# A change to a kernel

A Trainium2 kernel in raw Bass. Each change is traced through the code before it is run; then its result is given, and at the end why.

## The inputs

From the reference program:

~~~python
kernel_name = 'mk_metaformer_d2_conv_nchw128_r4_c515b0'
~~~

The reference program's inputs, by name, type and shape:

~~~text
x: float32 [4, 32, 28, 28]
L0_conv_w_shift1: float32 [32, 32, 1, 1]
L0_conv_w_add1: float32 [32, 32, 1, 1]
L0_conv_bn1_gamma: float32 [32]
L0_conv_bn1_beta: float32 [32]
L0_conv_bn1_mean: float32 [32]
L0_conv_bn1_var: float32 [32]
L0_conv_w_shift2: float32 [32, 32, 3, 3]
L0_conv_w_add2: float32 [32, 32, 3, 3]
L0_conv_bn2_gamma: float32 [32]
L0_conv_bn2_beta: float32 [32]
L0_conv_bn2_mean: float32 [32]
L0_conv_bn2_var: float32 [32]
L0_ffn_ffn_w1: float32 [33, 19, 32, 128]
L0_ffn_ffn_b1: float32 [33, 19, 128]
L0_ffn_ffn_w2: float32 [33, 19, 128, 32]
L0_ffn_ffn_b2: float32 [33, 19, 32]
L0_ffn_wq: float32 [33, 19, 32, 32]
L0_ffn_wk: float32 [33, 19, 32, 32]
L0_ffn_wv: float32 [33, 19, 32, 32]
L0_ffn_wo: float32 [33, 19, 32, 32]
L0_ffn_attn_mask: bool [33, 19]
L0_ffn_ffn_mask: bool [33, 19]
L1_conv_w1: float32 [32, 32, 3, 3]
L1_conv_b1: float32 [32]
L1_conv_w2: float32 [32, 32, 3, 3]
L1_conv_b2: float32 [32]
L1_conv_s_in: float32 [1]
L1_conv_s_a1: float32 [1]
L1_conv_s_a2: float32 [1]
L1_ffn_sigma: float32 [16]
L1_ffn_phi: float32 [1024, 16]
L1_ffn_M_u: float32 [4, 3, 32, 32]
L1_ffn_M_phi_plus: float32 [4, 16, 32, 32]
L1_ffn_M_phi_minus: float32 [4, 16, 32, 32]
L1_ffn_log_weights: float32 [4]
L1_ffn_gumbel: float32 [4]
~~~

## The kernel

This version passes the check below. Parts that the changes do not touch are left out, as marked.

~~~python
from contextlib import ExitStack, contextmanager
import concourse.bass as bass
from concourse import mybir
F32 = mybir.dt.float32
BF16 = mybir.dt.bfloat16
I32 = mybir.dt.int32
U32 = mybir.dt.uint32
U8 = mybir.dt.uint8
ALU = mybir.AluOpType
ACT = mybir.ActivationFunctionType
AX = mybir.AxisListType
ds = bass.ds
P = 128
NIMG, C, SIDE = 4, 32, 28
T = SIDE * SIDE
QU = T // 4
HT = T // 2
HROWS = SIDE // 2
PS_ = SIDE + 2
PADF = 904
NB, NOPS, HID = 33, 19, 128
STEPS = (3, 4, 3)
OPW = 1024
QT, NQ = 112, 7
NK = 16
NPH = T // 2
LE, LO = NPH + 127, NPH + 128
MAGIC = 12582912.0
SCALE = float(C) ** -0.5
SEGS = [(0, 49, 3), (49, 98, 2), (98, 196, 1), (196, 392, 0)]
PC = dict(g=0, be=2, mu=4, va=6, cb=8, sc=10, lw=13, gu=17, sg=21, n=25)
_c, CC = 0, {}
# ... lines 33 to 35 left out
    CC[_n] = _c
    _c += _w
CC["n"] = _c
def on_scalar(c8, cg):
    return (c8 + 2 * cg) % 8 in (0, 3, 6) or (c8, cg) == (5, 0)
RG = 3
DVE_BY = [0]
ACT_BY = [0]
# ... lines 44 to 47 left out
KINDS = ((2, 0, 0, 1, 0, 0, 1), (0, 2, 1, 0, 1, 0, 1), (1, 0, 1, 2, 0, 1, 0), (0, 1, 1, 0, 2, 1, 0))
def _row_plan():
    units = []
    for cg in range(4):
        on_act = [c8 for c8 in range(8) if on_scalar(c8, cg)]
        on_dve = [c8 for c8 in range(8) if not on_scalar(c8, cg)]
        acts = [(c8, (dw,)) for dw in range(3) for c8 in on_act]
        pairs = [(c8, (0, 1)) for c8 in on_dve[:3]]
        ones = [(c8, (2,)) for c8 in on_dve[:3]] + [(c8, (dw,)) for dw in range(3) for c8 in on_dve[3:]]
        units.append([(acts, ones, pairs)[KINDS[cg][p % 7]].pop(0) for p in range(21)])
    return [[units[cg][p] for cg in range(4)] for p in range(21)]
PLAN = _row_plan()
GROUPS = len(PLAN)
assert GROUPS % RG == 0
DVE_ROW = [0]
ACT_ROW = [0]
# ... lines 64 to 67 left out
PAIRS = sum(len(_u[1]) == 2 for _units in PLAN for _u in _units)
@contextmanager
def active_steps(e, code):
    assert STEPS[0] * STEPS[1] * STEPS[2] >= NB
    with e.Fori(0, STEPS[0]):
        with e.If(e.snap(code, min_val=0, max_val=4 * NB + 7) > 0):
            with e.Fori(0, STEPS[1]):
                with e.If(e.snap(code, min_val=0, max_val=4 * NB + 7) > 0):
                    with e.Fori(0, STEPS[2]):
                        c = e.snap(code, min_val=0, max_val=4 * NB + 7)
                        with e.If(c > 0):
                            yield c
                        e.nop()
                e.nop()
        e.nop()
def build(nc, x, par, con, ws1, wa1c, wa1r, ws2, wa2c, wa2r, amt, fmt, fwa, fwb, aw,
          cw1, cw2, phe, pho, mpp, mpm, mu, out):
    with ExitStack() as ctx:
        def sb(name, shape, dt=F32):
            return ctx.enter_context(nc.sbuf_tensor(name, shape, dt))
        def sem(name):
            return ctx.enter_context(nc.semaphore(name))
        PS = ctx.enter_context(nc.psum_tensor("PS", [P, 8, 512], F32))
        X = sb("X", [P, T]); XN = sb("XN", [P, T]); XC = sb("XC", [P, T]); SQ = sb("SQ", [P, T])
        SD = sb("SD", [P, T]); RS = sb("RS", [P, T]); SDC = sb("SDC", [P, QU]); RSC = sb("RSC", [P, QU]); Y1 = sb("Y1", [P, T])
# ... lines 93 to 95 left out
        RING = arena[:, 0:4 * RG * T].rearrange("p (n t) -> p n t", n=4 * RG)
        SCR = arena[:, :].rearrange("p (n t) -> p n t", n=2 * NQ)
        HIDT = arena[:, 0:4 * T].rearrange("p (n t) -> p n t", n=8)
        UEV = arena[:, 0:4 * T].rearrange("p (n t) -> p n t", n=8)
        HE = sb("HE", [P, NK, NPH]); HO = sb("HO", [P, NK, NPH + 1])
        QZ = sb("QZ", [P, 4, T])
        PAR = sb("PAR", [P, PC["n"]]); CON = sb("CON", [P, CC["n"]])
        WS1 = sb("WS1", [P, P]); WA1 = sb("WA1", [P, C]); WA1R = sb("WA1R", [P, C])
        WS2 = sb("WS2", [P, 9, P]); WA2 = sb("WA2", [P, 9 * C]); WA2R = sb("WA2R", [P, 9 * C])
        BN = sb("BN", [P, 24])
        AMT = sb("AMT", [P, NOPS * NB], U8); FMT = sb("FMT", [P, NOPS * NB], U8)
        AMF = XC[:, 0:NOPS * NB]; KEYT = sb("KEYT", [P, NOPS * NB])
        LOOK = sb("LOOK", [P, NOPS * NB]); NEXT = sb("NEXT", [P, NOPS]); CAND = sb("CAND", [P, NOPS]); MX8 = sb("MX8", [P, 8])
        KMAX = sb("KMAX", [P, 1]); PREV = sb("PREV", [P, 1])
        KINT = sb("KINT", [P, 1], I32); PINT = sb("PINT", [P, 1], I32)
        W1R = sb("W1R", [P, HID + 1]); W1B = sb("W1B", [P, 4, HID]); W2S = sb("W2S", [P, C + 1])
        B1S = W2S[:, C:C + 1]; B2S = W1R[:, HID:HID + 1]
        W4R = sb("W4R", [P, 4, C]); W4B = sb("W4B", [P, 4, P])
        VT = sb("VT", [P, NQ, P]); SMX = sb("SMX", [P, NQ])
        KEYS = Y1; TOP = SD
        AE = [X, XN, XC, SQ]
        CW1 = sb("CW1", [P, 9 * P]); CW2 = sb("CW2", [P, 9 * P])
        CQ1 = sb("CQ1", [P, 9 * P], BF16); CQ2 = sb("CQ2", [P, 9 * P], BF16)
        XQP = H1P[:, 0:PADF // 2].bitcast(BF16); HQP = H1P[:, PADF // 2:PADF].bitcast(BF16)
        WMX = sb("WMX", [P, 2]); WRW = sb("WRW", [P, 2]); QS = sb("QS", [P, 24])
        MPP = sb("MPP", [P, 4, P]); MPM = sb("MPM", [P, 4, P]); MSC = sb("MSC", [P, 4, P])
        ASEG = sb("ASEG", [P, 2, 4, P]); MUR = sb("MUR", [P, 4, 96]); MUS = sb("MUS", [P, 4, 96])
        MUB = sb("MUB", [P, 12, P]); WSM = sb("WSM", [P, 48]); WIX = sb("WIX", [P, 8], U32)
        UT = WS2[:, 0:8, :]
        XS9 = RS
        UPZ = CW1[:, 0:2 + 1024]
        URV = CW2[:, 0:1024]
        def con_(name, w=None, rows=P):
            a = CC[name]
            return CON[0:rows, a:a + (w or P)]
        def par_(name, i=0, w=1):
            return PAR[:, PC[name] + i:PC[name] + i + w]
        def half(ap, h):
            return ap[:, h * HT:(h + 1) * HT]
        def quarter(ap, q):
            return ap[:, q * QU:(q + 1) * QU]
        def rows(ap, h, dh=0, dw=0):
            v = ap[:, 0:PS_ * PS_].rearrange("p (a b) -> p a b", a=PS_)
            return v[:, h * HROWS + dh:h * HROWS + dh + HROWS, dw:dw + SIDE]
        def bank(b, w=HT, rows_=slice(0, P)):
            return PS[rows_, b, 0:w]
        def score_banks(b, j):
            return 0 if b and j == 0 else 2 * ((j + 1) % 2)
        def window(dh, dw):
            return Y2P[:, ds(dh * PS_ + dw, SIDE * PS_)].rearrange("p (a b) -> p a b", b=PS_)[:, :, 0:SIDE]
        def grid(ap):
            return ap.rearrange("p (a b) -> p a b", b=SIDE)
        SEL = {True: con_("sel1", 256).rearrange("p (c m) -> p c m", c=8),
               False: con_("sel2", 256).rearrange("p (c m) -> p c m", c=8)}
        s = {n: sem(n) for n in (
            "sp_woke x_in par_in con_in wa1_in w_a_in sum_in mask_in ws2_in cw_in strip_in mst_in "
            "ln_mean ln_cent ln_sq ln_var ln_sd ln_rs ln_bc ln_out con_head "
            "bn_sd bn_ready bn_chain pads zeroed c1_done y1_ready ring_free dve_unit pair_part act_unit adder_init adder_done "
            "h1_ready c2_done y2_ready xs9_ready xs9_chain h2_ready perm_done x1_tmp x1_ready "
            "key_chain key_ready row_done decided "
            "ffn_wa ffn_wb att_w ffn_diag ffn_h1 hid_act hid_dve ffn_out ffn_h att_diag wo_diag att_proj keys_done qz_act qz_dve v_proj v_done "
            "st_done score_cp top_step top_tr smax_done mrow_done less_max exp_done pv_done ae_done att_den att_rs att_bc att_wo att_num att_h "
            "wmx_part wmx_rows wmx_row wmx_bc wmx_all q_sc q_chain cq_chain cq_done x2_ready q_xin cc_done cv_relu cv_q x3_ready "
            "wexp w_soft w_chain sg_ready d_chain d_ready ar_done ut_done ut_ready urv_ready u_done uev_act uev_dve mix_done y_ready stored"
        ).split()}
# ... lines 161 to 163 left out
        def _(sp):
            sp.dma_start(X[:, :], x).then_inc(s["x_in"], 16)
            sp.dma_start(PAR[:, :], par).then_inc(s["par_in"], 16)
            sp.dma_start(WS1[:, :], ws1).then_inc(s["wa1_in"], 16)
            sp.dma_start(WA1[:, :], wa1c).then_inc(s["wa1_in"], 16)
            sp.dma_start(WA1R[:, :], wa1r).then_inc(s["sum_in"], 16)
            sp.dma_start(WA2R[:, :], wa2r).then_inc(s["sum_in"], 16)
            sp.dma_start(WS2[:, :, :], ws2).then_inc(s["ws2_in"], 16)
            sp.dma_start(WA2[:, :], wa2c).then_inc(s["w_a_in"], 16)
            sp.dma_start(AMT[0:1, :], amt).then_inc(s["mask_in"], 16)
            sp.dma_start(FMT[0:1, :], fmt).then_inc(s["mask_in"], 16)
            sp.dma_start(MPP[:, :, :], mpp).then_inc(s["mst_in"], 16)
            sp.dma_start(MPM[:, :, :], mpm).then_inc(s["mst_in"], 16)
            for b in range(NIMG):
                sp.dma_start(MUR[32 * b:32 * b + 32, :, :], mu).then_inc(s["mst_in"], 16)
            sp.dma_start(CW1[:, :], cw1).then_inc(s["cw_in"], 16)
            sp.dma_start(CW2[:, :], cw2).then_inc(s["cw_in"], 16)
            sp.dma_start(HE[:, :, :], bass.AP(phe.tensor, 0, [[1, P], [LE, NK], [1, NPH]])).then_inc(s["strip_in"], 16)
            sp.dma_start(HO[:, :, :], bass.AP(pho.tensor, 0, [[1, P], [LO, NK], [1, NPH + 1]])).then_inc(s["strip_in"], 16)
            sp.wait_ge(s["decided"], 1)
            code = sp.alloc_register("sp_code"); which = sp.alloc_register("sp_which")
            raw = sp.alloc_register("sp_raw")
            sp.load(raw, KINT[0:1, 0:1], bass_reorder=False)
            sp.reg_mov(code, sp.snap(raw) & (OPW - 1))
            chosen = sp.alloc_register("sp_chosen")
            sp.reg_mov(chosen, 1)
            with active_steps(sp, code) as c:
                op = NOPS - (sp.snap(raw, min_val=0, max_val=(NOPS + 1) * OPW - 1) >> OPW.bit_length() - 1)
                sp.reg_mov(which, (NB - (c >> 2)) * NOPS + op)
                w = sp.snap(which, min_val=0, max_val=NB * NOPS - 1)
                with sp.If((c & 1) > 0):
                    sp.dma_start(W4R[:, :, :].rearrange("p i m -> p (i m)"),
                                 aw[ds(w, 1), :, :].broadcast_to([NIMG, C, 4 * C])).then_inc(s["att_w"], 16)
                    sp.nop()
                with sp.If((c & 2) > 0):
                    sp.dma_start(W1R[:, :],
                                 fwa[ds(w, 1), :, :].broadcast_to([NIMG, C, HID + 1])).then_inc(s["ffn_wa"], 16)
                    sp.dma_start(W2S[:, :], fwb[ds(w, 1), :, :].rearrange("a h d -> (a h) d")).then_inc(s["ffn_wb"], 16)
                    sp.nop()
                n = sp.snap(chosen, min_val=1, max_val=NB)
                sp.wait_ge(s["decided"], n + 1)
                sp.sem_inc(s["sp_woke"], 1)
                sp.reg_add(chosen, chosen, 1)
                sp.load(raw, KINT[0:1, 0:1], bass_reorder=False)
                sp.reg_mov(code, sp.snap(raw) & (OPW - 1))
            sp.wait_ge(s["y_ready"], 2)
            sp.dma_start(out, Y1[:, :]).then_inc(s["stored"], 16)
            sp.wait_ge(s["stored"], 16)
# ... lines 212 to 224 left out
            def link(ins):
                nonlocal chain
                chain += 1
                ins.then_inc(s["d_chain"], 1)
                g.wait_ge(s["d_chain"], chain)
# ... lines 230 to 252 left out
            def qlink(ins):
                nonlocal cq
                cq += 1
                ins.then_inc(s["cq_chain"], 1)
                g.wait_ge(s["cq_chain"], cq)
# ... lines 258 to 273 left out
            g.tensor_tensor(xs, hs[:, 0:SIDE, :], hs[:, 1:1 + SIDE, :], ALU.add).then_inc(s["xs9_chain"], 1)
            g.wait_ge(s["xs9_chain"], 3)
            g.tensor_tensor(xs, xs, hs[:, 2:2 + SIDE, :], ALU.add).then_inc(s["xs9_ready"], 1)
        @block.scalar
        def _(a):
            def norm(k, eps):
                for h in range(2):
                    a.wait_ge(s["ln_cent"], 2 * k + h + 1)
                    a.activation(half(SQ, h), half(XC, h), ACT.Square).then_inc(s["ln_sq"], 1)
                a.wait_ge(s["ln_var"], k + 1)
                a.activation(SDC[:, :], bank(2, QU), ACT.Sqrt, bias=con_(eps, 1)).then_inc(s["ln_sd"], 1)
            a.wait_ge(s["w_chain"], 2)
            a.activation(WSM[:, 8:12], WSM[:, 4:8], ACT.Exp, accum_out=WSM[:, 12:13]).then_inc(s["wexp"], 1)
            a.wait_ge(s["par_in"], 16)
            a.wait_ge(s["con_head"], 16)
            a.activation(BN[:, 0:2], par_("va", 0, 2), ACT.Sqrt, bias=con_("eps5", 1)).then_inc(s["bn_sd"], 1)
            a.activation(WSM[:, 36:40], par_("sg", 0, 4), ACT.Sqrt).then_inc(s["sg_ready"], 1)
            a.wait_ge(s["sg_ready"], 1)
# ... lines 292 to 332 left out
            with active_steps(a, code) as c:
                with a.If((c & 1) > 0):
                    k = a.snap(na, min_val=0, max_val=NB)
                    a.wait_ge(s["att_proj"], k * 4 + 2)
                    for b in range(2):
                        q = slice(32 * b, 32 * b + 32)
                        a.activation(QZ[q, b, :].rearrange("p (h t) -> p h t", h=2), PS[q, 4:6, 0:HT],
                                     ACT.Copy).then_inc(s["qz_act"], 1)
                    def exponential(b, j):
                        a.wait_ge(s["less_max"], k * 28 + (NQ * b + j + 1))
                        tile = SCR[0:QT, NQ * (b % 2) + j, :]
                        a.activation(tile, tile, ACT.Exp, scale=SCALE).then_inc(s["exp_done"], 1)
                    def sums_out(b):
                        a.wait_ge(s["pv_done"], k * 16 + (4 * b + 4))
                        a.activation(AE[b][:, :].rearrange("p (h t) -> p h t", h=2), PS[:, 6:8, 0:HT],
                                     ACT.Copy).then_inc(s["ae_done"], 1)
                    for b in range(NIMG + 1):
                        for j in range(NQ):
                            if b < NIMG:
                                u = NQ * b + j
                                a.wait_ge(s["st_done"], k * 28 + (u + 1))
                                if b >= 2:
                                    a.wait_ge(s["pv_done"], k * 16 + (4 * (b - 2) + j // 2 + 1))
                                pr = score_banks(b, j)
                                a.activation(SCR[0:QT, NQ * (b % 2) + j, :].rearrange("p (h t) -> p h t", h=2),
                                             PS[0:QT, pr:pr + 2, 0:HT], ACT.Copy).then_inc(s["score_cp"], 1)
                            if b >= 2 and j == 0:
                                exponential(b - 2, NQ - 1)
# ... lines 361 to 366 left out
                    exponential(NIMG - 1, NQ - 1)
                    sums_out(NIMG - 1)
                    for h in range(2):
                        a.wait_ge(s["att_wo"], k * 2 + (h + 1))
                        a.activation(half(RS, h), bank(h), ACT.Copy).then_inc(s["att_num"], 1)
                    a.reg_add(na, na, 1)
                with a.If((c & 2) > 0):
                    k = a.snap(nf, min_val=0, max_val=NB)
                    a.wait_ge(s["ffn_wa"], k * 16 + 16)
                    a.wait_ge(s["ffn_wb"], k * 16 + 16)
                    for u in range(0, 8, 2):
                        a.wait_ge(s["ffn_h1"], k * 8 + (u + 1))
                        a.activation(HIDT[:, u, :], bank(u % 4), ACT.Relu, bias=B1S).then_inc(s["hid_act"], 1)
                    a.wait_ge(s["ffn_out"], k * 2 + 1)
                    a.activation(half(H, 0), bank(4), ACT.Identity, bias=B2S).then_inc(s["ffn_h"], 1)
                    a.reg_add(nf, nf, 1)
                n = a.snap(chosen, min_val=1, max_val=NB)
                a.wait_ge(s["decided"], n + 1)
                a.reg_add(chosen, chosen, 1)
                a.load(code, KINT[0:1, 0:1], bass_reorder=False)
# ... lines 387 to 408 left out
        def _(v):
            nln = 0
            def norm(k, src, dst, dst_free=None):
                for h in range(2):
                    v.wait_ge(s["ln_mean"], 2 * k + h + 1)
                    v.tensor_tensor(half(XC, h), half(src, h), bank(h), ALU.subtract).then_inc(s["ln_cent"], 1)
                v.wait_ge(s["ln_sd"], k + 1)
                v.reciprocal(RSC[:, :], SDC[:, :]).then_inc(s["ln_rs"], 1)
                for h in range(2):
                    v.wait_ge(s["ln_bc"], 2 * k + h + 1)
                    v.tensor_tensor(dst(h), half(XC, h), bank(h), ALU.mult).then_inc(s["ln_out"], 1)
            nw = 0
            def wl(ins):
                nonlocal nw
                nw += 1
                ins.then_inc(s["w_chain"], 1)
                v.wait_ge(s["w_chain"], nw)
# ... lines 426 to 445 left out
            def bl(ins):
                nonlocal nb
                nb += 1
                ins.then_inc(s["bn_chain"], 1)
                v.wait_ge(s["bn_chain"], nb)
# ... lines 451 to 475 left out
            def kl(ins):
                nonlocal nk
                nk += 1
                ins.then_inc(s["key_chain"], 1)
                v.wait_ge(s["key_chain"], nk)
# ... lines 481 to 492 left out
            def look_ahead():
                v.tensor_tensor(lk, b4, PREV[0:1, :].unsqueeze(2).to_broadcast([1, NOPS, NB]), ALU.is_lt)
                v.drain()
                v.tensor_tensor(lk, lk, kt, ALU.mult)
                v.drain()
                v.tensor_reduce(NEXT[0:1, :], lk, AX.X, ALU.max)
                v.drain()
                v.tensor_tensor(NEXT[0:1, :], NEXT[0:1, :], con_("opw", NOPS, 1), ALU.add)
                v.drain()
            def past():
                v.tensor_single_scalar(PINT[0:1, :], KINT[0:1, :], OPW - 4, ALU.bitwise_and)
                v.drain()
                v.tensor_copy(PREV[0:1, :], PINT[0:1, :])
                v.drain()
# ... lines 507 to 520 left out
            def ql(ins):
                nonlocal nq
                nq += 1
                ins.then_inc(s["q_chain"], 1)
                v.wait_ge(s["q_chain"], nq)
# ... lines 526 to 570 left out
            def decide(count):
                v.wait_ge(s["row_done"], count)
                row = PS[0:1, 6, 0:NOPS]
                v.tensor_reduce(KMAX[0:1, :], row, AX.X, ALU.max)
                v.drain()
                v.scalar_tensor_tensor(CAND[0:1, :], row, KMAX[0:1, :], NEXT[0:1, :], ALU.is_equal, ALU.mult)
                v.drain()
                v.tensor_reduce(KMAX[0:1, :], CAND[0:1, :], AX.X, ALU.max)
                v.drain()
                v.tensor_copy(KINT[0:1, :], KMAX[0:1, :]).then_inc(s["decided"], 1)
                v.drain()
            decide(1)
            code = v.alloc_register("v_code"); na = v.alloc_register("v_na"); nf = v.alloc_register("v_nf")
            v.wait_ge(s["decided"], 1)
            v.load(code, KINT[0:1, 0:1], bass_reorder=False)
            v.reg_mov(code, v.snap(code) & (OPW - 1))
# ... lines 587 to 589 left out
            with active_steps(v, code) as c:
                past()
                look_ahead()
                with v.If((c & 1) > 0):
                    k = v.snap(na, min_val=0, max_val=NB)
                    v.wait_ge(s["att_w"], k * 16 + 16)
                    for b in range(NIMG):
                        q = slice(32 * b, 32 * b + 32)
                        v.tensor_copy(W4B[q, 0:3, q], W4R[q, 0:3, :]).then_inc(s["att_diag"], 1)
                    v.tensor_copy(W4B[0:64, 3, 0:C], W4R[0:64, 3, :]).then_inc(s["wo_diag"], 1)
                    v.wait_ge(s["att_proj"], k * 4 + 4)
                    v.tensor_copy(KEYS[:, :].rearrange("p (h t) -> p h t", h=2), PS[:, 2:4, 0:HT]).then_inc(s["keys_done"], 1)
                    for b in range(2, NIMG):
                        q = slice(32 * b, 32 * b + 32)
                        v.tensor_copy(QZ[q, b, :].rearrange("p (h t) -> p h t", h=2), PS[q, 4:6, 0:HT]).then_inc(s["qz_dve"], 1)
                    v.wait_ge(s["v_proj"], k + 1)
                    v.tensor_copy(VT[0:QT, 0:4, :], PS[0:QT, 6, 0:512].rearrange("p (j m) -> p j m", j=4))
                    v.tensor_copy(VT[0:QT, 4:7, :], PS[0:QT, 7, 0:384].rearrange("p (j m) -> p j m", j=3)).then_inc(s["v_done"], 1)
                    def less_max(b, j):
                        v.wait_ge(s["mrow_done"], k * 4 + (b + 1))
                        tile = SCR[0:QT, NQ * (b % 2) + j, :].rearrange("p (h t) -> p h t", h=2)
                        v.tensor_tensor(tile, tile, PS[0:QT, 4:6, 0:HT], ALU.add).then_inc(s["less_max"], 1)
                    for b in range(NIMG):
                        for j in range(1, NQ):
                            v.wait_ge(s["score_cp"], k * 28 + (NQ * b + j + 1))
                            if j == 1:
                                if b:
                                    v.wait_ge(s["top_tr"], k * 4 + b)
                                before = SCR[0:QT, NQ * (b % 2), :]
                            else:
                                v.wait_ge(s["top_step"], k * 24 + (6 * b + j - 1))
                                before = TOP[0:QT, :]
                            v.tensor_tensor(TOP[0:QT, :], before, SCR[0:QT, NQ * (b % 2) + j, :], ALU.max).then_inc(s["top_step"], 1)
                            if b:
                                less_max(b - 1, j - 1)
                        v.wait_ge(s["top_tr"], k * 4 + (b + 1))
                        v.tensor_reduce(SMX[0:QT, 0:4], PS[0:QT, 2, 0:4 * QT].rearrange("p (j m) -> p j m", j=4), AX.X, ALU.max)
                        v.tensor_reduce(SMX[0:QT, 4:NQ], PS[0:QT, 3, 0:3 * QT].rearrange("p (j m) -> p j m", j=3), AX.X,
                                        ALU.max).then_inc(s["smax_done"], 1)
                        if b:
                            less_max(b - 1, NQ - 1)
                    for j in range(NQ):
                        less_max(NIMG - 1, j)
                    v.wait_ge(s["att_den"], k + 1)
                    v.reciprocal(RSC[:, :], bank(4, QU)).then_inc(s["att_rs"], 1)
                    for h in range(2):
                        v.wait_ge(s["att_num"], k * 2 + (h + 1))
                        v.wait_ge(s["att_bc"], k * 2 + (h + 1))
                        v.tensor_tensor(half(H, h), half(RS, h), bank(2 + h), ALU.mult).then_inc(s["att_h"], 1)
                    v.reg_add(na, na, 1)
                with v.If((c & 2) > 0):
                    k = v.snap(nf, min_val=0, max_val=NB)
                    v.wait_ge(s["ffn_wa"], k * 16 + 16)
                    for b in range(NIMG):
                        q = slice(32 * b, 32 * b + 32)
                        v.tensor_copy(W1B[q, b, :], W1R[q, 0:HID]).then_inc(s["ffn_diag"], 1)
                    v.wait_ge(s["ffn_wb"], k * 16 + 16)
                    for u in range(1, 8, 2):
                        v.wait_ge(s["ffn_h1"], k * 8 + (u + 1))
                        v.tensor_scalar(HIDT[:, u, :], bank(u % 4), B1S, 0.0, ALU.add, ALU.max).then_inc(s["hid_dve"], 1)
                    v.wait_ge(s["ffn_out"], k * 2 + 2)
                    v.tensor_scalar(half(H, 1), bank(5), B2S, None, ALU.add).then_inc(s["ffn_h"], 1)
                    v.reg_add(nf, nf, 1)
                n = v.snap(chosen, min_val=1, max_val=NB)
                decide(n + 1)
                v.reg_add(chosen, chosen, 1)
                v.load(code, KINT[0:1, 0:1], bass_reorder=False)
                v.reg_mov(code, v.snap(code) & (OPW - 1))
# ... lines 658 to 660 left out
            def quantise(src, dst, recip, low, high, tmp):
                ql(v.tensor_scalar(tmp, src, recip, low, ALU.mult, ALU.max))
                ql(v.tensor_scalar(tmp, tmp, high, MAGIC, ALU.min, ALU.add))
                return v.tensor_scalar(dst, grid(tmp) if len(dst.shape) == 3 else tmp, -MAGIC, None, ALU.add)
# ... lines 665 to 691 left out
        def _(t):
            def mm(out_, lhsT, rhs, start=True, stop=True):
                return t.matmul(out_, lhsT, rhs, start=start, stop=stop, skip_group_check=True)
            def spread(h, to):
                for q in (2 * h, 2 * h + 1):
                    last = mm(PS[:, to + h, QU * (q % 2):QU * (q % 2) + QU], con_("spread", 512)[:, P * q:P * q + P], RSC[:, :])
                return last
            def norm(k, src):
                for h in range(2):
                    mm(bank(h), con_("bones"), half(src, h)).then_inc(s["ln_mean"], 1)
                for q in range(4):
                    t.wait_ge(s["ln_sq"], 2 * k + q // 2 + 1)
                    last = mm(PS[32 * q:32 * q + 32, 2, 0:QU], con_("vsel", C), quarter(SQ, q))
                last.then_inc(s["ln_var"], 1)
                t.wait_ge(s["ln_rs"], k + 1)
                for h in range(2):
                    spread(h, 0).then_inc(s["ln_bc"], 1)
# ... lines 709 to 715 left out
            def group(c8s, slot):
                for h in range(2):
                    for cg in range(4):
                        last = mm(PS[32 * cg:32 * cg + 32, 6 + h, 0:HT], SEL[on_scalar(c8s[cg], cg)][:, c8s[cg], :],
                                  half(RING[:, 4 * slot + cg, :], h), start=False, stop=False)
                return last
# ... lines 722 to 763 left out
            def token_row():
                mm(PS[0:1, 6, 0:32], H[:, 0:1], con_("ident", 32)).then_inc(s["row_done"], 1)
# ... lines 766 to 773 left out
            with active_steps(t, code) as c:
                with t.If((c & 1) > 0):
# ... lines 776 to 785 left out
                    def scores(b, j):
                        u, pr = NQ * b + j, score_banks(b, j)
                        if j == 0:
                            t.wait_ge(s["qz_act" if b < 2 else "qz_dve"], k * 2 + (b % 2 + 1))
                        if b and j < 2:
                            t.wait_ge(s["score_cp"], k * 28 + (u if j else u - 1))
                        elif j > 2 or (b == 0 and j == 2):
                            t.wait_ge(s["score_cp"], k * 28 + (u - 1))
                        for h in range(2):
                            last = mm(PS[0:QT, pr + h, 0:HT], KEYS[:, QT * j:QT * j + QT], half(QZ[:, b, :], h))
                        last.then_inc(s["st_done"], 1)
                    def maxima_transposed(b):
                        t.wait_ge(s["top_step"], k * 24 + (6 * b + 6))
                        for j in range(NQ):
                            last = mm(PS[0:QT, 2 + j // 4, QT * (j % 4):QT * (j % 4) + QT], TOP[0:QT, QT * j:QT * j + QT],
                                      con_("ident", QT, QT))
                        last.then_inc(s["top_tr"], 1)
                    def maxima_spread(b):
                        t.wait_ge(s["smax_done"], k * 4 + (b + 1))
                        if b:
                            t.wait_ge(s["less_max"], k * 28 + NQ * b)
                        else:
                            t.wait_ge(s["qz_act"], k * 2 + 2)
                            t.wait_ge(s["qz_dve"], k * 2 + 2)
                        for lo in (0, 112, 224, 336, 392, 448, 560, 672):
                            j, h = lo // QT, lo // HT
                            n = min(QT * (j + 1), HT if lo < HT else T) - lo
                            last = mm(PS[0:QT, 4 + h, lo - HT * h:lo - HT * h + n], SMX[0:QT, j:j + 1].to_broadcast([QT, QT]),
                                      con_("nident", QT, QT)[:, lo - QT * j:lo - QT * j + n])
                        last.then_inc(s["mrow_done"], 1)
                    def weigh(b, pair):
                        t.wait_ge(s["exp_done"], k * 28 + (NQ * b + min(2 * pair + 2, NQ)))
                        if pair == 0:
                            if b:
                                t.wait_ge(s["ae_done"], k * 4 + b)
                            else:
                                t.wait_ge(s["v_done"], k + 1)
                        for h in range(2):
                            for w in range(2):
                                for e in range(2):
                                    j = 2 * pair + e
                                    if j < NQ:
                                        q = 64 * w + 32 * e
                                        last = mm(PS[q:q + 32, 6 + h, 0:HT],
                                                  con_("ones", C, QT) if w else VT[0:QT, j, 32 * b:32 * b + 32],
                                                  half(SCR[0:QT, NQ * (b % 2) + j, :], h), pair == 0, j + 2 >= NQ)
                        last.then_inc(s["pv_done"], 1)
                    for b in range(NIMG):
                        for j in range(NQ):
                            scores(b, j)
                            if b >= 1 and j == 0:
                                if b >= 2:
                                    weigh(b - 2, 2)
                                maxima_transposed(b - 1)
                            if b >= 1 and j == 1:
                                if b >= 2:
                                    weigh(b - 2, 3)
                                maxima_spread(b - 1)
                            if b >= 1 and j in (5, 6):
                                weigh(b - 1, j - 5)
                    maxima_transposed(NIMG - 1)
                    weigh(NIMG - 2, 2)
                    maxima_spread(NIMG - 1)
                    weigh(NIMG - 2, 3)
                    for pair in range(4):
                        weigh(NIMG - 1, pair)
                    t.wait_ge(s["wo_diag"], k + 1)
                    t.wait_ge(s["ae_done"], k * 4 + 4)
                    for b in range(NIMG):
                        for q in range(4):
                            last = mm(PS[32 * q:32 * q + 32, 4, 0:QU], con_("dsel")[:, 32 * b:32 * b + 32], quarter(AE[b], q),
                                      b == 0, b == 3)
                    last.then_inc(s["att_den"], 1)
                    for h in range(2):
                        for b in range(NIMG):
                            last = mm(PS[32 * b:32 * b + 32, h, 0:HT], W4B[:, 3, 0:C], half(AE[b], h))
                        last.then_inc(s["att_wo"], 1)
                    t.wait_ge(s["att_rs"], k + 1)
                    for h in range(2):
                        spread(h, 2).then_inc(s["att_bc"], 1)
                    t.wait_ge(s["att_h"], k * 2 + 2)
                    t.reg_add(na, na, 1)
                with t.If((c & 2) > 0):
                    k = t.snap(nf, min_val=0, max_val=NB)
                    t.wait_ge(s["zeroed"], 4)
                    for h in range(2):
                        for b in range(NIMG):
                            u = 4 * h + b
                            if h == 0:
                                t.wait_ge(s["ffn_diag"], k * 4 + (b + 1))
                            if u >= 4:
                                t.wait_ge(s["hid_act" if u % 2 == 0 else "hid_dve"], k * 4 + (u - 4) // 2 + 1)
# ... lines 878 to 941 left out
            def mixed(grp):
                g, a2, odd = grp // 4, (grp // 2) % 2, grp % 2
                t.wait_ge(s["uev_act"], 2 * grp + 2)
                t.wait_ge(s["uev_dve"], 2 * grp + 2)
                for lo, hi, sgm in SEGS:
                    for b in range(4):
                        last = mm(PS[32 * b:32 * b + 32, 6 + a2, lo:hi], ASEG[:, odd, sgm, 32 * g:32 * g + 32],
                                  UEV[:, (4 * grp + b) % 8, lo:hi], False, False)
                last.then_inc(s["mix_done"], 1)
# ... lines 951 to 956 left out
def _constants():
    import numpy as np
    con = np.zeros((P, CC["n"]), np.float32)
# ... lines 960 to 972 left out
        con[r, CC["perm"] + 32 * b + 8 * cg + c8] = 1.0
    con[:, CC["ones"]:CC["ones"] + P] = 1.0
    for b in range(NIMG):
        con[[64, 96], CC["dsel"] + 40 * b:CC["dsel"] + 40 * b + 8] = 1.0
        con[32 * b:32 * b + 32, CC["vsel"] + 8 * b:CC["vsel"] + 8 * b + 8] = 1.0 / 32.0
        for q in range(4):
            a = CC["spread"] + P * q + 32 * b
# ... lines 980 to 986 left out
def _diag(w):
    import numpy as np
    z = np.zeros((NIMG, C, w.shape[1], NIMG, C), w.dtype)
    for b in range(NIMG):
        z[b, :, :, b, :] = w
    return z.reshape(P, w.shape[1], P)
def _layout(i):
# ... lines 994 to 996 left out
    co_of_bc = np.tile(np.arange(C), NIMG)
# ... lines 998 to 1017 left out
    def mst(m):
        return m.reshape(4, 4, 4, C, C).transpose(2, 3, 0, 1, 4).reshape(P, 4, P)
    def conv(w):
        return _diag(w.reshape(C, C, 9).transpose(1, 2, 0)).reshape(P, 9 * P)
    return {
        "x": i["x"].reshape(P, T), "par": par, "con": _constants(),
        "ws1": _diag(i["L0_conv_w_shift1"].reshape(C, 1, C).transpose(2, 1, 0)).reshape(P, P),
        "wa1c": np.tile(i["L0_conv_w_add1"].reshape(C, C).T, (NIMG, 1)),
        "wa1r": i["L0_conv_w_add1"].reshape(C, C)[co_of_r],
        "ws2": ws2r,
        "wa2c": np.tile(wa2.transpose(1, 2, 0).reshape(C, 9 * C), (NIMG, 1)),
# ... lines 1029 to 1038 left out
def kernel(**inputs):
    import numpy as np
    import concourse.bacc as bacc
    from concourse.bass_utils import run_bass_kernel_spmd
    arrays = {k: np.ascontiguousarray(v) for k, v in _layout({k: np.asarray(v) for k, v in inputs.items()}).items()}
    nc = bacc.Bacc("TRN2", target_bir_lowering=False, num_devices=1)
    args = [nc.dram_tensor(f"in_{n}", a.shape, mybir.dt.from_np(a.dtype), kind="ExternalInput").ap() for n, a in arrays.items()]
    out = nc.dram_tensor("out_y", (P, T), F32, kind="ExternalOutput").ap()
    build(nc, *args, out)
    r = run_bass_kernel_spmd(nc, [{f"in_{n}": a for n, a in arrays.items()}], core_ids=[0])
    return r.results[0]["out_y"].reshape(NIMG, C, SIDE, SIDE)
~~~

## The check

Each version is built for the chip and then run in the instruction-level simulator with its race detector on. The run must end, and the outputs must be finite and agree with the reference within bounds. A version can fail by a data race, a semaphore race, a deadlock, NaN or inf, wrong values, a read of memory that it has not written, or a refusal by the build. The simulator fills memory that was never written with NaN and refuses most reads of bytes that still belong to an earlier tile.

## Change 1, to the kernel above

~~~diff
--- before.py
+++ after.py
@@ -22,6 +22,10 @@
 STEPS = (3, 4, 3)
 OPW = 1024
 QT, NQ = 112, 7
+EARLY = (5, 5, 5, 2)
+SUMS = sum(EARLY) - NIMG
+def sums_by(b, j):
+    return sum(EARLY[:b]) - b + j
 NK = 16
 NPH = T // 2
 LE, LO = NPH + 127, NPH + 128
@@ -110,10 +114,11 @@
         KINT = sb("KINT", [P, 1], I32); PINT = sb("PINT", [P, 1], I32)
         W1R = sb("W1R", [P, HID + 1]); W1B = sb("W1B", [P, 4, HID]); W2S = sb("W2S", [P, C + 1])
         B1S = W2S[:, C:C + 1]; B2S = W1R[:, HID:HID + 1]
-        W4R = sb("W4R", [P, 4, C]); W4B = sb("W4B", [P, 4, P])
+        W4R = sb("W4R", [P, 4, C]); W4B = sb("W4B", [P, 3, P])
         VT = sb("VT", [P, NQ, P]); SMX = sb("SMX", [P, NQ])
         KEYS = Y1; TOP = SD
         AE = [X, XN, XC, SQ]
+        ESUM = [RS, Y2P[:, 0:T]]
         CW1 = sb("CW1", [P, 9 * P]); CW2 = sb("CW2", [P, 9 * P])
         CQ1 = sb("CQ1", [P, 9 * P], BF16); CQ2 = sb("CQ2", [P, 9 * P], BF16)
         XQP = H1P[:, 0:PADF // 2].bitcast(BF16); HQP = H1P[:, PADF // 2:PADF].bitcast(BF16)
@@ -148,13 +153,13 @@
         SEL = {True: con_("sel1", 256).rearrange("p (c m) -> p c m", c=8),
                False: con_("sel2", 256).rearrange("p (c m) -> p c m", c=8)}
         s = {n: sem(n) for n in (
-            "sp_woke x_in par_in con_in wa1_in w_a_in sum_in mask_in ws2_in cw_in strip_in mst_in "
+            "sp_woke g_read x_in par_in con_in wa1_in w_a_in sum_in mask_in ws2_in cw_in strip_in mst_in "
             "ln_mean ln_cent ln_sq ln_var ln_sd ln_rs ln_bc ln_out con_head "
             "bn_sd bn_ready bn_chain pads zeroed c1_done y1_ready ring_free dve_unit pair_part act_unit adder_init adder_done "
             "h1_ready c2_done y2_ready xs9_ready xs9_chain h2_ready perm_done x1_tmp x1_ready "
             "key_chain key_ready row_done decided "
-            "ffn_wa ffn_wb att_w ffn_diag ffn_h1 hid_act hid_dve ffn_out ffn_h att_diag wo_diag att_proj keys_done qz_act qz_dve v_proj v_done "
-            "st_done score_cp top_step top_tr smax_done mrow_done less_max exp_done pv_done ae_done att_den att_rs att_bc att_wo att_num att_h "
+            "ffn_wa ffn_wb att_w ffn_diag ffn_h1 hid_act hid_dve ffn_out ffn_h att_diag att_proj keys_done qz_act qz_dve v_proj v_done "
+            "st_done score_cp top_step top_tr smax_done mrow_done less_max exp_done pv_done sum_step den_done ae_done att_rs att_bc att_wo att_num att_h "
             "wmx_part wmx_rows wmx_row wmx_bc wmx_all q_sc q_chain cq_chain cq_done x2_ready q_xin cc_done cv_relu cv_q x3_ready "
             "wexp w_soft w_chain sg_ready d_chain d_ready ar_done ut_done ut_ready urv_ready u_done uev_act uev_dve mix_done y_ready stored"
         ).split()}
@@ -274,6 +279,33 @@
             g.tensor_tensor(xs, hs[:, 0:SIDE, :], hs[:, 1:1 + SIDE, :], ALU.add).then_inc(s["xs9_chain"], 1)
             g.wait_ge(s["xs9_chain"], 3)
             g.tensor_tensor(xs, xs, hs[:, 2:2 + SIDE, :], ALU.add).then_inc(s["xs9_ready"], 1)
+            g.wait_ge(s["decided"], 1)
+            code = g.alloc_register("g_code"); na = g.alloc_register("g_na"); chosen = g.alloc_register("g_chosen")
+            g.load(code, KINT[0:1, 0:1], bass_reorder=False)
+            g.reg_mov(code, g.snap(code) & (OPW - 1))
+            g.sem_inc(s["g_read"], 1)
+            g.reg_mov(na, 0)
+            g.reg_mov(chosen, 1)
+            with active_steps(g, code) as c:
+                with g.If((c & 1) > 0):
+                    k = g.snap(na, min_val=0, max_val=NB)
+                    for b in range(NIMG):
+                        esum = ESUM[b % 2][0:QT, :]
+                        for j in range(1, EARLY[b]):
+                            g.wait_ge(s["exp_done"], k * 28 + (NQ * b + j + 1))
+                            if j > 1:
+                                g.wait_ge(s["sum_step"], k * SUMS + sums_by(b, j - 1))
+                            elif b >= 2:
+                                g.wait_ge(s["den_done"], k * 4 + (b - 1))
+                            before = esum if j > 1 else SCR[0:QT, NQ * (b % 2), :]
+                            g.tensor_tensor(esum, before, SCR[0:QT, NQ * (b % 2) + j, :], ALU.add).then_inc(s["sum_step"], 1)
+                    g.reg_add(na, na, 1)
+                n = g.snap(chosen, min_val=1, max_val=NB)
+                g.wait_ge(s["decided"], n + 1)
+                g.reg_add(chosen, chosen, 1)
+                g.load(code, KINT[0:1, 0:1], bass_reorder=False)
+                g.reg_mov(code, g.snap(code) & (OPW - 1))
+                g.sem_inc(s["g_read"], 1)
         @block.scalar
         def _(a):
             def norm(k, eps):
@@ -343,7 +375,7 @@
                         tile = SCR[0:QT, NQ * (b % 2) + j, :]
                         a.activation(tile, tile, ACT.Exp, scale=SCALE).then_inc(s["exp_done"], 1)
                     def sums_out(b):
-                        a.wait_ge(s["pv_done"], k * 16 + (4 * b + 4))
+                        a.wait_ge(s["pv_done"], k * 8 + (2 * b + 2))
                         a.activation(AE[b][:, :].rearrange("p (h t) -> p h t", h=2), PS[:, 6:8, 0:HT],
                                      ACT.Copy).then_inc(s["ae_done"], 1)
                     for b in range(NIMG + 1):
@@ -352,7 +384,11 @@
                                 u = NQ * b + j
                                 a.wait_ge(s["st_done"], k * 28 + (u + 1))
                                 if b >= 2:
-                                    a.wait_ge(s["pv_done"], k * 16 + (4 * (b - 2) + j // 2 + 1))
+                                    a.wait_ge(s["pv_done"], k * 8 + (2 * (b - 2) + j // 4 + 1))
+                                    if j < EARLY[b - 2]:
+                                        a.wait_ge(s["sum_step"], k * SUMS + sums_by(b - 2, max(j, 1)))
+                                    else:
+                                        a.wait_ge(s["den_done"], k * 4 + (b - 1))
                                 pr = score_banks(b, j)
                                 a.activation(SCR[0:QT, NQ * (b % 2) + j, :].rearrange("p (h t) -> p h t", h=2),
                                              PS[0:QT, pr:pr + 2, 0:HT], ACT.Copy).then_inc(s["score_cp"], 1)
@@ -367,6 +403,7 @@
                     exponential(NIMG - 1, NQ - 1)
                     sums_out(NIMG - 1)
                     for h in range(2):
+                        a.wait_ge(s["den_done"], k * 4 + 4)
                         a.wait_ge(s["att_wo"], k * 2 + (h + 1))
                         a.activation(half(RS, h), bank(h), ACT.Copy).then_inc(s["att_num"], 1)
                     a.reg_add(na, na, 1)
@@ -595,8 +632,7 @@
                     v.wait_ge(s["att_w"], k * 16 + 16)
                     for b in range(NIMG):
                         q = slice(32 * b, 32 * b + 32)
-                        v.tensor_copy(W4B[q, 0:3, q], W4R[q, 0:3, :]).then_inc(s["att_diag"], 1)
-                    v.tensor_copy(W4B[0:64, 3, 0:C], W4R[0:64, 3, :]).then_inc(s["wo_diag"], 1)
+                        v.tensor_copy(W4B[q, :, q], W4R[q, 0:3, :]).then_inc(s["att_diag"], 1)
                     v.wait_ge(s["att_proj"], k * 4 + 4)
                     v.tensor_copy(KEYS[:, :].rearrange("p (h t) -> p h t", h=2), PS[:, 2:4, 0:HT]).then_inc(s["keys_done"], 1)
                     for b in range(2, NIMG):
@@ -630,8 +666,8 @@
                             less_max(b - 1, NQ - 1)
                     for j in range(NQ):
                         less_max(NIMG - 1, j)
-                    v.wait_ge(s["att_den"], k + 1)
-                    v.reciprocal(RSC[:, :], bank(4, QU)).then_inc(s["att_rs"], 1)
+                    v.wait_ge(s["den_done"], k * 4 + 4)
+                    v.reciprocal(RSC[:, :].rearrange("p (a b) -> p a b", a=2), PS[:, 6:8, HT:HT + QU // 2]).then_inc(s["att_rs"], 1)
                     for h in range(2):
                         v.wait_ge(s["att_num"], k * 2 + (h + 1))
                         v.wait_ge(s["att_bc"], k * 2 + (h + 1))
@@ -651,6 +687,7 @@
                     v.tensor_scalar(half(H, 1), bank(5), B2S, None, ALU.add).then_inc(s["ffn_h"], 1)
                     v.reg_add(nf, nf, 1)
                 n = v.snap(chosen, min_val=1, max_val=NB)
+                v.wait_ge(s["g_read"], n)
                 decide(n + 1)
                 v.reg_add(chosen, chosen, 1)
                 v.load(code, KINT[0:1, 0:1], bass_reorder=False)
@@ -813,52 +850,55 @@
                             last = mm(PS[0:QT, 4 + h, lo - HT * h:lo - HT * h + n], SMX[0:QT, j:j + 1].to_broadcast([QT, QT]),
                                       con_("nident", QT, QT)[:, lo - QT * j:lo - QT * j + n])
                         last.then_inc(s["mrow_done"], 1)
-                    def weigh(b, pair):
-                        t.wait_ge(s["exp_done"], k * 28 + (NQ * b + min(2 * pair + 2, NQ)))
-                        if pair == 0:
+                    def weigh(b, four):
+                        t.wait_ge(s["exp_done"], k * 28 + (NQ * b + min(4 * four + 4, NQ)))
+                        if four == 0:
                             if b:
                                 t.wait_ge(s["ae_done"], k * 4 + b)
                             else:
                                 t.wait_ge(s["v_done"], k + 1)
                         for h in range(2):
-                            for w in range(2):
-                                for e in range(2):
-                                    j = 2 * pair + e
-                                    if j < NQ:
-                                        q = 64 * w + 32 * e
-                                        last = mm(PS[q:q + 32, 6 + h, 0:HT],
-                                                  con_("ones", C, QT) if w else VT[0:QT, j, 32 * b:32 * b + 32],
-                                                  half(SCR[0:QT, NQ * (b % 2) + j, :], h), pair == 0, j + 2 >= NQ)
+                            for j in range(4 * four, min(4 * four + 4, NQ)):
+                                q = 32 * (j % 4)
+                                last = mm(PS[q:q + 32, 6 + h, 0:HT], VT[0:QT, j, 32 * b:32 * b + 32],
+                                          half(SCR[0:QT, NQ * (b % 2) + j, :], h), four == 0, j + 4 >= NQ)
                         last.then_inc(s["pv_done"], 1)
+                    def weights_summed(b):
+                        t.wait_ge(s["ae_done"], k * 4 + (b + 1))
+                        t.wait_ge(s["sum_step"], k * SUMS + sums_by(b, EARLY[b] - 1))
+                        tiles = [ESUM[b % 2]] + [SCR[:, NQ * (b % 2) + j, :] for j in range(EARLY[b], NQ)]
+                        for n, tile in enumerate(tiles):
+                            for e in range(2):
+                                for q in range(4):
+                                    a0 = QU * q + QU // 2 * e
+                                    last = mm(PS[32 * q:32 * q + 32, 6 + e, HT:HT + QU // 2],
+                                              con_("dsel", P, QT)[:, 32 * b:32 * b + 32], tile[0:QT, a0:a0 + QU // 2],
+                                              b == 0 and n == 0, b == NIMG - 1 and n == len(tiles) - 1)
+                        last.then_inc(s["den_done"], 1)
                     for b in range(NIMG):
                         for j in range(NQ):
                             scores(b, j)
                             if b >= 1 and j == 0:
+                                maxima_transposed(b - 1)
                                 if b >= 2:
-                                    weigh(b - 2, 2)
-                                maxima_transposed(b - 1)
+                                    weigh(b - 2, 1)
                             if b >= 1 and j == 1:
-                                if b >= 2:
-                                    weigh(b - 2, 3)
                                 maxima_spread(b - 1)
-                            if b >= 1 and j in (5, 6):
-                                weigh(b - 1, j - 5)
+                            if b >= 2 and j == 3:
+                                weights_summed(b - 2)
+                            if b >= 1 and j == 6:
+                                weigh(b - 1, 0)
                     maxima_transposed(NIMG - 1)
-                    weigh(NIMG - 2, 2)
+                    weigh(NIMG - 2, 1)
                     maxima_spread(NIMG - 1)
-                    weigh(NIMG - 2, 3)
-                    for pair in range(4):
-                        weigh(NIMG - 1, pair)
-                    t.wait_ge(s["wo_diag"], k + 1)
+                    weights_summed(NIMG - 2)
+                    weigh(NIMG - 1, 0)
+                    weigh(NIMG - 1, 1)
+                    weights_summed(NIMG - 1)
                     t.wait_ge(s["ae_done"], k * 4 + 4)
-                    for b in range(NIMG):
-                        for q in range(4):
-                            last = mm(PS[32 * q:32 * q + 32, 4, 0:QU], con_("dsel")[:, 32 * b:32 * b + 32], quarter(AE[b], q),
-                                      b == 0, b == 3)
-                    last.then_inc(s["att_den"], 1)
                     for h in range(2):
                         for b in range(NIMG):
-                            last = mm(PS[32 * b:32 * b + 32, h, 0:HT], W4B[:, 3, 0:C], half(AE[b], h))
+                            last = mm(PS[32 * b:32 * b + 32, h, 0:HT], W4R[:, 3, :], half(AE[b], h))
                         last.then_inc(s["att_wo"], 1)
                     t.wait_ge(s["att_rs"], k + 1)
                     for h in range(2):
@@ -973,7 +1013,7 @@
         con[r, CC["perm"] + 32 * b + 8 * cg + c8] = 1.0
     con[:, CC["ones"]:CC["ones"] + P] = 1.0
     for b in range(NIMG):
-        con[[64, 96], CC["dsel"] + 40 * b:CC["dsel"] + 40 * b + 8] = 1.0
+        con[:, CC["dsel"] + 40 * b:CC["dsel"] + 40 * b + 8] = 1.0
         con[32 * b:32 * b + 32, CC["vsel"] + 8 * b:CC["vsel"] + 8 * b + 8] = 1.0 / 32.0
         for q in range(4):
             a = CC["spread"] + P * q + 32 * b
~~~

### Trace

1. The diff, hunk by hunk.
   - Constants: EARLY, SUMS, sums_by.
   - W4B shrinks from 4 to 3 planes.
   - ESUM = [RS, Y2P[:, 0:T]].
   - Semaphores: g_read, sum_step and den_done are added; wo_diag and att_den are removed.
   - GpSimd: a new controlled loop adds SCR tiles into ESUM and increments sum_step.
   - Scalar: pv_done stride goes from 16 to 8, with new waits on sum_step and den_done before score copies and before RS is written.
   - Vector: the wo copy is removed, the reciprocal now reads PS banks 6 and 7, columns 392:490, and there is a g_read wait before decide.
   - TensorE: weigh works in fours over four quadrants of banks 6 and 7. weights_summed writes banks 6 and 7, columns 392:490. The schedule changes, and the wo product reads W4R[:, 3, :].
   - _constants: dsel has ones on every row.

2. Counts of sum_step. EARLY = (5,5,5,2), so SUMS = 17 - 4 = 13. sums_by(0,j) = j with j 1..4; sums_by(1,j) = 4+j, last 8; sums_by(2,j) = 8+j, last 12; sums_by(3,1) = 13. GpSimd issues 4+4+4+1 = 13 additions. Each j > 1 waits for the previous total, so the read of esum is ordered even between Q7 cores. The counts agree.

3. Can the scalar engine overwrite a SCR tile that GpSimd still reads? Image b writes the slots of b-2. For b=2, j=0 the wait is sum_step >= k*13+1, whose addition reads slots 0 and 1. j=1 waits for 1, j=2 for 2, j=4 for 4. j=5 and 6 wait for den_done >= k*4+1, which covers the direct TensorE reads of tiles 5 and 6. For b=3, j=4 the wait is sums_by(1,4) = 8. The waits `a.wait_ge(s["sum_step"], ...)` and `a.wait_ge(s["den_done"], ...)` close this. pv_done: 2 per image, 8 per step; j=0..3 wait for 2(b-2)+1 and j=4..6 for 2(b-2)+2. These match the two weigh calls.

4. ESUM reuse. ESUM[0] is RS. For b=2, j=1 GpSimd waits for den_done >= k*4+1, after image 0's read of RS. For b=3 it waits for +2, after image 1's read of Y2P. The scalar write `half(RS, h)` follows den_done + 4. The next step's write to RS follows exp_done of that step, which follows this step's decision and therefore att_h. Y2P's printed readers are in the conv stage before the loop; any later use would be in lines left out.

5. Register loop on GpSimd. g_read becomes 1 after the first load of KINT, and vector waits for g_read >= n with n = 1 before decide(2) overwrites KINT. After decide(2), GpSimd loads and increments to 2, and so on. The wait `g.wait_ge(s["decided"], n + 1)` pairs with it. No miscount.

6. Does a cycle arise? At b=2, TensorE runs scores(2,3), then weights_summed(0), which waits for ae_done 1 and sum_step 4. sum_step 4 needs exp_done 5, from image 0's early exponentials. ae_done 1 needs sums_out(0), whose position lies in lines 361 to 366, left out. Scalar needs TensorE only up to scores(2,3) to reach j=3. If sums_out runs by then, nothing is cyclic. The old code already had all of image 0's weigh calls issued after scores(2,1). The printed lines do not show a cycle.

7. The wo product. AE[b] now holds four partial sums, in quadrants j%4, for the 32 channels of image b. `W4R[:, 3, :]` is loaded by a broadcast over NIMG, so its four 32-row blocks are equal and K=128 adds the four partials. SP rewrites W4R only after decided n+1, which follows row_done, issued on TensorE after this product. Both removed waits go with removed increments: wo_diag and att_den have no remaining printed user. W4B[q, :, q] has 3 planes against W4R[q, 0:3, :]; the shapes match.

8. Layout of the denominators. For e in 0,1 and q in 0..3, a0 = 196q + 98e. The output is partitions 32q..32q+31 of bank 6+e, columns 392:490, which is 98 wide and below 512. The lhsT slice of dsel for image b has ones in columns 40b..40b+7 of dsel, which within `[:, 32 * b:32 * b + 32]` are columns 8b..8b+7. So image b contributes to eight rows of each quadrant and gives exact zeros to the other 24. The final value relies on accumulation over all four images. The reciprocal view [P, 2, 98] matches RSC as [P, 2, 98], one PSUM input, fp32: legal. Its read follows den_done + 4.

9. Flags. weights_summed has start only at `b == 0 and n == 0` and expects later images to add. weigh uses `four == 0` as start, in bank 6+h, quadrant q, columns 0:392. Do the two groups interfere? They share bank and quadrant, with disjoint columns. The Trainium skill's PSUM page says that a first_mm matmul clears the written bits of the whole 2 KiB bank on the quadrants it writes, and that a later matmul without first_mm overwrites where the bit is clear.

10. Order on TensorE, by hand:
   - b=1, j=6: weigh(0,0), start. b=2, j=0: weigh(0,1).
   - b=2, j=3: weights_summed(0). n=0 starts, n=1 and n=2 (tiles 5 and 6) add. Rows 8..31 of each quadrant hold 0, rows 0..7 hold image 0's sums.
   - b=2, j=6: weigh(1,0), start in banks 6 and 7, all four quadrants (q = 32*(j % 4) for j 0..3). The bits of columns 392:490 are cleared; the data remains.
   - b=3, j=3: weights_summed(1), n=0, start False. The bits are clear, so this overwrites all 32 rows. Rows 0..7 become 0 and rows 8..15 get image 1. n=1 and 2 then add.
   - b=3, j=6: weigh(2,0) clears again. After the loop, weights_summed(2) overwrites: image 1's rows become 0.
   - weigh(3,0) clears; weights_summed(3) overwrites: image 2's rows become 0. Its five further tiles, j = 2..6, add.
   
   TensorE matmuls complete in program order, so this is the same on every schedule.

11. Could the start at image 0 harm the pv data instead? weights_summed(0) clears the bits after weigh(0,1) and after ae_done 1, and weigh(1,0) starts afresh. weights_summed(b) never falls between weigh(b',0) and weigh(b',1): weigh(1,0) is at b=2 j=6, weigh(1,1) at b=3 j=0. The pv groups survive; only the denominators are lost.

12. Consequence. At den_done + 4 only rows 24..31 of each quadrant are nonzero. `v.reciprocal(RSC[:, :]...)` reads zeros for images 0, 1 and 2 and gives inf in RSC. spread then multiplies RSC by a constant matrix with zero entries; 0 times inf is NaN, so the products for the fourth image are spoiled too. H takes NaN through `half(H, h)`. Some of _constants is left out, but the dsel columns are printed, and inf in RSC does not depend on the rest.

13. Bank conflicts: weights_summed waits for ae_done of its image before touching banks 6 and 7, and vector reads them after den_done. The next row product into bank 6 follows att_h. None found.

14. Weighing. The waits and counts agree, and the least visible item is the order of sums_out in unseen lines. The certain fault is the shared bank: three later start flags clear the bits of an accumulation that is still open. The first sign should be inf from the reciprocal of zero, then NaN in H. The forecast is a failure by NaN or inf whenever an attention step is chosen, with finite wrong values as the weaker alternative.

Verdict before the run: it produces NaN or inf (chance of passing: 10 in 100).

### Result

The version produced NaN or inf.

~~~text
NonfiniteError: RSC has 18816 nonfinite elements, 75%
~~~

## Trying a fix

Steps 10 and 12 found this fault. RSC has 128 × 196 = 25088 elements; its 18816 nonfinite ones, 75%, are the rows of images 0, 1 and 2. A repair can keep the denominators' written bits, so later images' `weigh` may add onto zeros without a start flag.

~~~diff
--- before.py
+++ after.py
@@ -160,5 +160,5 @@
             "key_chain key_ready row_done decided "
             "ffn_wa ffn_wb att_w ffn_diag ffn_h1 hid_act hid_dve ffn_out ffn_h att_diag att_proj keys_done qz_act qz_dve v_proj v_done "
-            "st_done score_cp top_step top_tr smax_done mrow_done less_max exp_done pv_done sum_step den_done ae_done att_rs att_bc att_wo att_num att_h "
+            "st_done score_cp top_step top_tr smax_done mrow_done less_max exp_done pv_done sum_step den_done ae_cp ae_done att_rs att_bc att_wo att_num att_h "
             "wmx_part wmx_rows wmx_row wmx_bc wmx_all q_sc q_chain cq_chain cq_done x2_ready q_xin cc_done cv_relu cv_q x3_ready "
             "wexp w_soft w_chain sg_ready d_chain d_ready ar_done ut_done ut_ready urv_ready u_done uev_act uev_dve mix_done y_ready stored"
@@ -377,6 +377,11 @@
                     def sums_out(b):
                         a.wait_ge(s["pv_done"], k * 8 + (2 * b + 2))
-                        a.activation(AE[b][:, :].rearrange("p (h t) -> p h t", h=2), PS[:, 6:8, 0:HT],
-                                     ACT.Copy).then_inc(s["ae_done"], 1)
+                        moved = a.activation(AE[b][:, :].rearrange("p (h t) -> p h t", h=2), PS[:, 6:8, 0:HT], ACT.Copy)
+                        if b == NIMG - 1:
+                            moved.then_inc(s["ae_done"], 1)
+                        else:
+                            moved.then_inc(s["ae_cp"], 1)
+                            a.wait_ge(s["ae_cp"], k * (NIMG - 1) + (b + 1))
+                            a.mul(PS[:, 6:8, 0:HT], PS[:, 6:8, 0:HT], 0.0).then_inc(s["ae_done"], 1)
                     for b in range(NIMG + 1):
                         for j in range(NQ):
@@ -862,5 +867,5 @@
                                 q = 32 * (j % 4)
                                 last = mm(PS[q:q + 32, 6 + h, 0:HT], VT[0:QT, j, 32 * b:32 * b + 32],
-                                          half(SCR[0:QT, NQ * (b % 2) + j, :], h), four == 0, j + 4 >= NQ)
+                                          half(SCR[0:QT, NQ * (b % 2) + j, :], h), b == 0 and four == 0, j + 4 >= NQ)
                         last.then_inc(s["pv_done"], 1)
                     def weights_summed(b):
~~~

After `weights_summed(0)` no start flag touches banks 6 and 7 until its sums are read, so all four images add up. Columns 0:392 are zeroed before `ae_done` for images 0 to 2, so adding and overwriting agree. `ae_cp` rises three per attention step, matching its wait. The new risks are the in-place `a.mul` on PSUM and a later fault that the inf hid; both look small. Chance of passing: 86 in 100.

The patched version passed the check.

The pass confirms that the open sums survive once `weigh` starts a group for image 0 alone; no chip ran the patched version. It cures the fault. It gives up the bank reset by flag for one scalar pass over columns 0:392 that each later image's first `weigh` awaits. The pass after image 0 is spare, since `weights_summed(0)` clears those bits itself; no run tested the patch without it.

## Why change 1 failed

The deciding rule is from the Trainium skill's PSUM page: a start clears the written bits of the whole bank on the quadrants written, and a later matmul without a start overwrites where the bit is clear.

The old kernel was protected because its bank 4 denominator matmuls ran consecutively, with no second start in any quadrant before its sum was complete.

The skill page measured the rule on trn2, so a chip would be harmed too; not run there.

The trace in hindsight. Steps 9 and 10 decided it, and step 12 carried it to the reciprocal. Recounted: 13 additions and 8 `pv_done` per attention step, and 24 lost rows per quadrant.

Step 6 is false in "all of image 0's weigh calls issued after scores(2,1)": the old calls followed scores (1,5), (1,6), (2,0) and (2,1), so only the last came after it.

Step 6's freedom from a cycle rested on the left-out place of `sums_out`, and the reuse of Y2P in step 4 rested on lines that are not printed. The patched version keeps that place and those lines, and its pass bears both out. Step 12's NaN through `spread` rested partly on left-out constants, and the message, which names RSC only, does not settle it. No second fault showed.

To carry over. When a new accumulation stays open in a PSUM bank and quadrant that another matmul group also uses, list every start flag there in issue order; disjoint columns do not protect the open sum.
